# A change to a kernel

A Trainium2 kernel in raw Bass for eight cores. Each change is traced through the code before it is run; then its result is given, and at the end why.

## The inputs

From the reference program:

~~~python
kernel_name = 'mk_conv_seq_d2_conv_nchw64_r2_8c1685'
~~~

The reference program's inputs, by name, type and shape, before any split over the cores:

~~~text
x: float32 [32, 32, 32, 32]
L0_conv_pe_g: float32 [32]
L0_conv_pe_b: float32 [32]
L0_conv_norm1_g: float32 [2, 32]
L0_conv_norm1_b: float32 [2, 32]
L0_conv_qkv_w: float32 [2, 32, 96]
L0_conv_qkv_b: float32 [2, 96]
L0_conv_proj_w: float32 [2, 32, 32]
L0_conv_proj_b: float32 [2, 32]
L0_conv_rpb: float32 [2, 225, 8]
L0_conv_norm2_g: float32 [2, 32]
L0_conv_norm2_b: float32 [2, 32]
L0_conv_fc1_w: float32 [2, 32, 64]
L0_conv_fc1_b: float32 [2, 64]
L0_conv_fc2_w: float32 [2, 64, 32]
L0_conv_fc2_b: float32 [2, 32]
L1_conv_Wg: float32 [16, 32]
L1_conv_bg: float32 [16]
L1_conv_Wz: float32 [32, 16]
L1_conv_bz: float32 [32]
~~~

## The kernel

This version passes the check below. Parts that the changes do not touch are left out, as marked.

~~~python
from contextlib import ExitStack
import numpy as np
import concourse.bass as bass
from concourse import mybir
F32 = mybir.dt.float32
F32R = mybir.dt.float32r
ACT = mybir.ActivationFunctionType
ALU = mybir.AluOpType
AX_X = mybir.AxisListType.X
P = 128
CORES = 8
C, SIDE = 32, 32
QUAD = P // C
IMGS = QUAD
TOK = SIDE * SIDE
WS, SHIFT, NH = 8, 4, 8
HD = C // NH
WTOK = WS * WS
SCALE = HD ** -0.5
HID = 2 * C
CI = C // 2
EPS = 1e-5
HALF = 512
HALVES = TOK // HALF
UNITS0 = (SIDE // WS) * (SIDE // (2 * WS))
GCOL = 32
EXP_AND_LN, GELU = 6, 10
def shape_constants():
# ... lines 29 to 36 left out
    spread = np.zeros((P, QUAD, QUAD, C), f)
    for t in range(QUAD):
        for i in range(QUAD):
            spread[C * t + i, t, i] = 1
    cols["spread"] = spread.reshape(P, QUAD * P)
    cols["eps"] = np.full((P, 1), EPS, f)
    cols["onehot"] = np.tile(np.eye(WTOK, dtype=f), (2, 2))
# ... lines 44 to 53 left out
    ind = np.zeros((P, 4, 2, WTOK), f)
# ... lines 55 to 61 left out
    cols["shift"] = (p[:, None] == (p - x + 16 + x % 16)[None]).astype(f)
    tok = np.arange(WTOK)
    ry, rx = tok // WS >= WS - SHIFT, tok % WS >= WS - SHIFT
    mask = np.zeros((P, 3, WTOK), f)
# ... lines 66 to 68 left out
    cols["mask"] = mask.reshape(P, 3 * WTOK)
    kind_of = 2 * ry + rx
    cls = np.zeros((P, 2, WTOK), f)
    off = np.zeros((P, 3, WTOK), f)
# ... lines 73 to 80 left out
    cols["off"] = off.reshape(P, 3 * WTOK)
# ... lines 82 to 85 left out
    cols["den"] = np.tile(p[:, None] % 32 == CI, (1, C)).astype(f)
# ... lines 87 to 93 left out
def window_pairs():
    y, x = np.divmod(np.arange(WTOK), WS)
    return (y[:, None] - y[None] + WS - 1) * (2 * WS - 1) + x[:, None] - x[None] + WS - 1
def lay_out(w):
# ... lines 98 to 101 left out
    for b in range(2):
        for name, key, at in (("n1g", "norm1_g", 0), ("n1b", "norm1_b", 0), ("n2g", "norm2_g", 0), ("n2b", "norm2_b", 0),
                              ("qb", "qkv_b", 0), ("kb", "qkv_b", C), ("vb", "qkv_b", 2 * C), ("pb", "proj_b", 0),
# ... lines 105 to 123 left out
    biases = np.stack([by_query, by_key], 1).reshape(2, 2, WTOK, NH * WTOK)
    return *beside(cols), biases
def build(nc, x, consts, spans, weights, places, biases, out):
    ctx = ExitStack()
    with ctx:
        def sb(name, shape, dt=F32, where=ctx):
            return where.enter_context(nc.sbuf_tensor(name, shape, dt))
        def sem(name):
            return ctx.enter_context(nc.semaphore(name))
        ps = ctx.enter_context(nc.psum_tensor("ps", [P, 8, HALF], F32))
# ... lines 134 to 136 left out
        def const(name):
            return cst[:, spans[name][0]:spans[name][1]]
        ident, centre = const("ident"), const("centre")
        img4, head8 = const("img4"), const("head8")
        mask = const("mask").rearrange("p (t m) -> p t m", t=3)
# ... lines 142 to 144 left out
        byq = sb("byq", [P, 2, NH * WTOK])
        byk = sb("byk", [P, 2, NH * WTOK])
        bmq = sb("bmq", [P, 4, NH, WTOK], F32R)
        bst = sb("bst", [P, 2, NH * WTOK], F32R)
        sc1 = sb("sc1", [P, 2, 3 * C])
        sc2 = sb("sc2", [P, 2, HID])
        wq = sb("wq", [P, 2, QUAD, C])
        wk = sb("wk", [P, 2, QUAD, C])
        wv = sb("wv", [P, 2, QUAD, C])
        wp = sb("wp", [P, 2, 2, C])
        w1 = sb("w1", [P, 2, 2, QUAD, C])
        w2 = sb("w2", [P, 2, 2, QUAD, C])
        folds = sb("folds", [P, 2, 6])
        def fold(blk, c):
            return folds[:, blk, c:c + 1]
        wg1 = sb("wg1", [P, GCOL])
        wghi = sb("wghi", [P, GCOL], F32R)
        wglo = sb("wglo", [P, GCOL], F32R)
        wgt = sb("wgt", [P, GCOL])
        wgu = sb("wgu", [P, GCOL])
        gw = sb("gw", [P, GCOL], F32R)
        gv = sb("gv", [P, 2, 8, GCOL])
        xq = sb("xq", [P, 2 * IMGS, P])
        hi4 = sb("hi4", [P, TOK], F32R)
        lo4 = sb("lo4", [P, TOK], F32R)
        lop = sb("lop", [P, QUAD, TOK], F32R)
        rop = sb("rop", [P, QUAD, TOK], F32R)
        m16 = sb("m16", [P, 2, 8, 2])
        m8 = sb("m8", [P, 2, 4])
        cr = sb("cr", [4, 2, P], F32R)
        ys = sb("ys", [P, 2, HALF])
        nd2 = sb("nd2", [P, 2, 2 * P])
        rcp = sb("rcp", [P, 2, P])
        tmp = sb("tmp", [P, 2, P])
        res = sb("res", [P, 2, P // SIDE, SIDE])
        sq = sb("sq", [P, HALVES, HALF])
        sd = sb("sd", [P, HALVES, P])
        rs = sb("rs", [P, HALVES, P])
        ge = sb("ge", [P, 2, 2, HALF])
        qm = sb("qm", [P, 2, 4, 2, WTOK], F32R)
        kbx = sb("kbx", [P, 2, 4, NH, WTOK], F32R)
        qx = sb("qx", [P, 2, 2, NH, WTOK])
        keyhot = sb("keyhot", [P, P], F32R)
        cls = sb("cls", [P, P], F32R)
        off = sb("off", [P, 3, WTOK], F32R)
# ... lines 190 to 196 stand in the diff
        mneg = sb("mneg", [P, 2, 32])
        mrow = sb("mrow", [P, 2, 32])
# ... lines 199 to 204 stand in the diff
        s_x = [sem(f"s_x{h}") for h in range(HALVES)]
        s_wts, s_rest, s_bm, s_biask = (
            sem("s_wts"), sem("s_rest"), sem("s_bm"), [sem(f"s_biask{b}") for b in range(2)])
        p_set, p_mask, s_onehot, s_ind, s_gw, s_bq0, s_bk0 = [sem(n) for n in (
            "p_set", "p_mask", "s_onehot", "s_ind", "s_gw", "s_bq0", "s_bk0")]
        s_byk, s_byhi, s_bst = sem("s_byk"), sem("s_byhi"), sem("s_bst")
        s_foldmm, s_fold, s_set = sem("s_foldmm"), sem("s_fold"), sem("s_set")
        s_wset = sem("s_wset")
        (s_cen, s_kept, s_sq, s_var, s_sd, s_rstd, s_bc, s_norm, s_aff, s_f1, s_gelu, s_f2, s_mres) = [
# ... lines 214 to 221 stand in the diff
        n_ops = [sem(f"n_ops{i}") for i in range(QUAD)]
        n_c = [sem(f"n_c{u}") for u in range(HALVES * IMGS)]
        n_first = [sem(f"n_first{n}") for n in range(2)]
        n_xq = [sem(f"n_xq{u}") for u in range(HALVES * IMGS)]
        n_out = [sem(f"n_out{n}") for n in range(2)]
        def after(eng, signal, count):
            if count > 0:
                eng.wait_ge(signal, count)
        def units(n, body):
            for i in range(n):
                body(i // 2, i % 2, lambda off: 0 <= i + off < n)
        varsel = const("varsel")
        spread = const("spread").rearrange("p (t n) -> p t n", t=QUAD)
        def half_cols(t, h):
            return t[:, h * HALF:(h + 1) * HALF]
        def turned(h):
            first = h * HALF + SHIFT * SIDE
            count = min(HALF, TOK - first)
            return [(first, count, 0)] + [(0, HALF - count, count)] * (count < HALF)
        def token_half(n, h):
            return turned(h) if n == 4 else [(h * HALF, HALF, 0)]
        def norm_banks(n, h):
            if h == 0 and n in (2, 4):
                return 2, 2, 2
            if (n, h) == (3, 0):
                return 1, 7, 4
            if (n, h) == (3, 1):
                return 6, 6, 6
            return 2 * h, 2 * h + 1, 4 + h
        def pcen(n, h):
            return ps[:, norm_banks(n, h)[0], :]
        def pvar(n, h):
            return ps[:, norm_banks(n, h)[1], 0:P]
        def pbc(n, h):
            return ps[:, norm_banks(n, h)[2], :]
        def centred(pe, n, h, src):
            for first, count, to in token_half(n, h):
                mm = nc.tensor.matmul(pcen(n, h)[:, to:to + count], centre, src[:, first:first + count], start=True, stop=True)
            mm.then_inc(s_cen[h], 1)
        def variances(pe, n, h):
            pe.wait_ge(s_sq[h], n + 1)
            for t in range(QUAD):
                mm = nc.tensor.matmul(pvar(n, h)[C * t:C * t + C], varsel, sq[:, h, t * P:(t + 1) * P],
                                      start=True, stop=True)
            mm.then_inc(s_var[h], 1)
        def factors(pe, n, h):
            pe.wait_ge(s_rstd[h], n + 1)
            for t in range(QUAD):
                mm = nc.tensor.matmul(pbc(n, h)[:, t * P:(t + 1) * P], spread[:, t], rs[:, h], start=True, stop=True)
            mm.then_inc(s_bc[h], 1)
        def keep_clock(bank, n):
            for _ in range(n):
                nc.tensor.matmul(ps[:, bank, 0:P], centre, centre, start=True, stop=True)
# ... lines 275 to 277 left out
        def deviations(act, n, h):
            act.wait_ge(s_var[h], n + 1)
            nc.scalar.activation(sd[:, h], pvar(n, h), ACT.Ln, bias=const("eps")).then_inc(s_sd[h], 1)
            act.wait_ge(s_sd[h], n + 1)
            nc.scalar.activation(rs[:, h], sd[:, h], ACT.Exp, scale=-0.5).then_inc(s_rstd[h], 1)
        def kept(act, n, h, dst):
            act.wait_ge(s_cen[h], n + 1)
            nc.scalar.activation(half_cols(dst, h), pcen(n, h), ACT.Copy).then_inc(s_kept[h], 1)
# ... lines 286 to 294 left out
            nc.scalar.add_instruction(mybir.InstLoadActFuncSet(name=nc.get_next_instruction_name(), act_func_set_id=number))
        def hidden(h, f):
            return ps[:, 2 + f if h else 3 - f, :]
        def expand(pe, blk, h):
            pe.wait_ge(s_norm[h], 2 * blk + 3)
            for f in range(2):
                nc.tensor.matmul(hidden(h, f), w1[:, blk, f].rearrange("p a b -> p (a b)"),
                                 half_cols(hn, h), start=True, stop=True).then_inc(s_f1[h], 1)
        def gelu(act, blk, h, f):
            act.wait_ge(s_f1[h], 2 * blk + f + 1)
            nc.scalar.activation(ge[:, h, f, :], hidden(h, f), ACT.Gelu,
                                 bias=fold(blk, 4 + f)).then_inc(s_gelu[h], 1)
        def contract(pe, blk, h):
            pe.wait_ge(s_gelu[h], 2 * blk + 2)
            for f in range(2):
                mm = nc.tensor.matmul(ps[:, 4 + h, :], w2[:, blk, f].rearrange("p a b -> p (a b)"), ge[:, h, f, :],
                                      start=(f == 0), stop=(f == 1))
            mm.then_inc(s_f2[h], 1)
        def mlp_residual(dve, blk, h):
            dve.wait_ge(s_f2[h], blk + 1)
            bank = ps[:, 4 + h, :]
            if blk == 1:
                for first, count, to in turned(h):
                    own = xb[:, first:first + count]
                    op = nc.vector.scalar_tensor_tensor(own, bank[:, to:to + count], v("f2b1"), own, ALU.add, ALU.add)
                op.then_inc(s_mres[h], 1)
                return
            bank, from_rows, to_rows = [t.rearrange("p (y x) -> p y x", x=SIDE) for t in (bank, half_cols(xa, h), half_cols(xb, h))]
            for x0, x1, tx in ((SHIFT, SIDE, 0), (0, SHIFT, SIDE - SHIFT)):
                op = nc.vector.scalar_tensor_tensor(to_rows[:, :, tx:tx + x1 - x0], bank[:, :, x0:x1], v("f2b0"),
                                                    from_rows[:, :, x0:x1], ALU.add, ALU.add)
            op.then_inc(s_mres[h], 1)
        def strip(blk, it):
            if blk == 0:
                return [(0, WS, WS * it)]
            if it < SIDE // WS - 1:
                return [(0, WS, WS * it + SHIFT)]
            return [(0, SHIFT, SIDE - SHIFT), (SHIFT, SHIFT, 0)]
        pq = ps[:, 0, 0:P].rearrange("p (w n) -> p w n", w=2)
        pvv = ps[:, 0, P:2 * P].rearrange("p (i g e d) -> p i g e d", i=IMGS, e=2, d=HD)
        pk = ps[:, 0, 2 * P:3 * P].rearrange("p (w n) -> p w n", w=2)
        EXP_BANKS = (1, 4, 5, 7)
# ... lines 337 to 346 stand in the diff
        def masked_kind(u):
            if u < UNITS0:
                return None
            it, k = divmod(u % UNITS0, 2)
            return (1, 2)[k] if it == SIDE // WS - 1 else (None, 0)[k]
        def bias_query_loads(u):
            return 16 * ((0, 0) if u < UNITS0 else (2, 4) if u < 2 * UNITS0 - 2 else (4, 8))[u % 2]
        def pairs(tile, b, a):
            return tile[:, b].rearrange("p (w a) x n -> p w a x n", a=2)[:, :, a]
        def half_of(blk, u):
            return (u % UNITS0 // 2) // 2 if blk == 0 else min(u % UNITS0 // 2, 1)
        def att_tensor(pe, u0, n, mlp, ahead, src):
            blk = u0 // n
            end = u0 + n
            def values(u, b, keyed):
# ... lines 362 to 376 stand in the diff
                if at == 0:
                    pe.wait_ge(a_qm, u + 1)
                    pe.wait_ge(a_kb, 2 * u + 1)
                    after(pe, s_biask[b], bias_query_loads(u))
                if at == 2:
                    pe.wait_ge(a_kb, 2 * u + 2)
                    if u == u0:
                        pe.wait_ge(a_kbd, blk + 1)
                after(pe, a_red, 4 * u + at - 1)
                nc.tensor.matmul(ps[:, 2 + at % 2, :], qm[:, b, t].rearrange("p j n -> p (j n)"),
                                 kbx[:, b, t].rearrange("p h m -> p (h m)"), start=True, stop=True).then_inc(a_mx, 1)
            def exp_scores(u, b):
                pe.wait_ge(a_k32, u + 1)
                pe.wait_ge(a_qx, u + 1)
                after(pe, a_exp, 4 * u)
                for w in range(2):
                    for i in range(IMGS):
                        r = slice(C * i, C * i + C)
                        nc.tensor.matmul(ps[WTOK * w:WTOK * w + WTOK, EXP_BANKS[i], :], k32[r, b, w],
                                         qx[r, b, w].rearrange("p h n -> p (h n)"), start=True, stop=False)
                kind = masked_kind(u)
                for i in range(IMGS):
                    o = ps[:, EXP_BANKS[i], :]
                    nc.tensor.matmul(o, keyhot[:], bst[:, blk], start=False, stop=False)
                    if kind is not None:
                        nc.tensor.matmul(o, cls[:], off[:, kind].unsqueeze(1).broadcast_to([P, NH, WTOK]),
                                         start=False, stop=False)
                    if i == 0:
                        pe.wait_ge(a_mxx, u + 1)
                    nc.tensor.matmul(o, ind[:, i], mxx[:, b].rearrange("p h n -> p (h n)"),
                                     start=False, stop=True).then_inc(a_s, 1)
            def sums(u, b):
# ... lines 409 to 433 stand in the diff
                                              start=True, stop=True)
                mm.then_inc(a_pr, 1)
            values(u0, 0, u0)
            queries_keys(u0, 0)
            ahead(0)
            pe.wait_ge(a_vx, u0 + 1)
            queries_keys(u0 + 1, 1)
            if blk == 0:
                keep_clock(7, 4)
            for at in range(2):
                if blk == 1:
                    pe.wait_ge(s_gelu[1], at + 1)
                max_scores(u0, 0, at)
            ahead(1)
            max_scores(u0, 0, 2)
            max_scores(u0, 0, 3)
            if blk == 0:
                keep_clock(7, 4)
            ahead(2)
            ahead(3)
            if blk == 1:
                pe.wait_ge(s_mres[1], 1)
            for u in range(u0, end):
                b = u % 2
                if u == end - 1:
                    pe.wait_ge(a_red, 4 * end)
                    pe.wait_ge(a_res, u0 + n // 2)
                    centred(pe, mlp, 0, src)
                exp_scores(u, b)
                if u == u0:
                    ahead(4)
                if u + 1 < end:
                    max_scores(u + 1, 1 - b, 0)
                    max_scores(u + 1, 1 - b, 1)
                else:
                    pe.wait_ge(s_kept[0], mlp + 1)
                    variances(pe, mlp, 0)
                if u + 2 < end:
                    queries_keys(u + 2, b)
                if u + 1 < end:
                    max_scores(u + 1, 1 - b, 2)
                if u > u0:
                    denominators(u - 1, 1 - b)
                if u + 1 < end:
                    values(u + 1, 1 - b, min(u + 3, end))
                    max_scores(u + 1, 1 - b, 3)
# ... lines 480 to 487 stand in the diff
            keep_clock(5, 5)
            contract(pe, blk, 0)
            keep_clock(5, 6)
            project(end - 1, 1, end)
        def att_scalar(act, u0, n, mlp, ahead):
            blk = u0 // n
            end = u0 + n
            def queries(u, b):
                act.wait_ge(a_qk, u + 1)
                after(act, a_qm, u - 1)
                after(act, a_qx, u - 1)
                nc.scalar.activation(q32[:, b], pq, ACT.Identity, bias=fold(blk, 0)).then_inc(a_q32, 1)
            def keys(u, b):
                after(act, a_s, 4 * u - 4)
                after(act, a_kb, 2 * u - 2)
                if u == u0 + 2:
                    act.wait_ge(a_kbd, blk + 1)
                nc.scalar.activation(k32[:, b], pk, ACT.Identity, bias=fold(blk, 1)).then_inc(a_k32, 1)
            def max_queries(u, b):
                act.wait_ge(a_q32, u + 1)
                after(act, a_mx, 4 * u - 4)
                for a in range(2):
                    for j in range(2):
                        r = slice(64 * a + C * j, 64 * a + C * j + C)
                        op = nc.scalar.activation(pairs(qm, b, a)[r, :, j], q32[r, b], ACT.Copy)
                op.then_inc(a_qm, 1)
            def exps(u, b, i):
                after(act, a_pv, u - 1)
                act.wait_ge(a_s, 4 * u + i + 1)
                nc.scalar.activation(ex[:, b, i, :], ps[:, EXP_BANKS[i], :], ACT.Exp).then_inc(a_exp, 1)
            def values(u, b):
                act.wait_ge(a_v, u + 1)
                after(act, a_pv, u - 1)
                for w in range(2):
                    r = slice(64 * w, 64 * w + 64)
                    for e in range(2):
                        at = 8 * e + HD * w
                        op = nc.scalar.activation(
                            vx[r, b].rearrange("p i (g e) c -> p i g e c", e=2)[:, :, :, e, at:at + HD],
                            pvv[r, :, :, e], ACT.Copy)
                op.then_inc(a_vx, 1)
# ... lines 529 to 535 stand in the diff
            max_queries(u0, 0)
            ahead(0)
            queries(u0 + 1, 1)
            keys(u0 + 1, 1)
            max_queries(u0 + 1, 1)
            ahead(1)
            ahead(2)
            for u in range(u0, end):
                b = u % 2
                if u == end - 1:
                    squares(act, mlp, 0)
                    kept(act, mlp, 0, hn)
                for i in range(IMGS):
                    exps(u, b, i)
# ... lines 550 to 555 stand in the diff
                    max_queries(u + 2, b)
# ... lines 557 to 562 stand in the diff
            table(EXP_AND_LN)
        def att_vector(dve, u0, n, tokens, mlp, ahead):
            rows = tokens[:].rearrange("p (y x) -> p y x", x=SIDE)
            blk = u0 // n
            end = u0 + n
            def spread(u, b):
                dve.wait_ge(a_q32, u + 1)
                after(dve, a_s, 4 * u - 4)
                nc.vector.tensor_tensor(
                    qx[:, b], q32[:, b].unsqueeze(2).broadcast_to([P, 2, NH, WTOK]),
                    head8.unsqueeze(1).unsqueeze(3).broadcast_to([P, 2, NH, WTOK]), ALU.mult).then_inc(a_qx, 1)
            def first_keys(u):
                dve.wait_ge(a_k32, u + 1)
                after(dve, a_mx, 4 * u)
                r = slice(64, P)
                nc.vector.tensor_tensor(
                    pairs(kbx, 0, 1)[r], k32[r, 0].unsqueeze(2).broadcast_to([64, 2, NH, WTOK]),
                    head8[r].unsqueeze(1).unsqueeze(3).broadcast_to([64, 2, NH, WTOK]), ALU.mult).then_inc(a_kbd, 1)
            def maxima(u, b, at):
                t = TILES[at]
                dve.wait_ge(a_mx, 4 * u + at + 1)
                nc.vector.tensor_reduce(mneg[:, b, NH * t:NH * t + NH],
                                        ps[:, 2 + at % 2, :].rearrange("p (h m) -> p h m", h=NH), AX_X, ALU.max,
                                        negate=True).then_inc(a_red, 1)
            def max_spread(u, b):
                dve.wait_ge(a_red, 4 * u + 4)
                nc.vector.transpose(mrow[:, b], mneg[:, b]).then_inc(a_mt, 1)
                dve.wait_ge(a_mt, u + 1)
                after(dve, a_s, 4 * u - 4)
                nc.vector.tensor_tensor(mxx[:, b].rearrange("p h (s n) -> p (h s) n", s=2),
# ... lines 593 to 604 stand in the diff
                for w in range(2):
                    window = ppr(u)[:, w, :].rearrange("p (r s) -> p r s", s=WS)
                    for r, count, y in strip(blk, it):
                        at = rows[:, y:y + count, 16 * b + 8 * w:16 * b + 8 * w + 8]
                        op = nc.vector.scalar_tensor_tensor(at, window[:, r:r + count], fold(blk, 3), at,
                                                            ALU.add, ALU.add)
                op.then_inc(a_res, 1)
            ahead(0)
            first_keys(u0)
            if blk == 0:
                spread(u0, 0)
            for at in range(4):
                maxima(u0, 0, at)
                if at == 1:
                    ahead(1)
            max_spread(u0, 0)
            if blk == 1:
                spread(u0, 0)
            ahead(2)
            for u in range(u0, end):
                b = u % 2
                if u - 3 >= u0:
# ... lines 627 to 643 stand in the diff
            nc.vector.tensor_tensor(ots[:, 1], nd[:, 1], rden[:, 1], ALU.mult).then_inc(a_ots, 1)
            residual(end - 2)
            mlp_residual(dve, blk, 0)
            residual(end - 1)
# ... lines 648 to 662 stand in the diff
                after(pool, a_mx, 4 * u - 4)
                pool.wait_ge(a_hs, staged)
                after(pool, a_ots, u - 3)
                for a in range(1 if u == u0 else 2):
                    r = slice(64 * a, 64 * a + 64)
                    nc.gpsimd.tensor_tensor(
                        pairs(kbx, b, a)[r], k32[r, b].unsqueeze(2).broadcast_to([64, 2, NH, WTOK]),
                        head8[r].unsqueeze(1).unsqueeze(3).broadcast_to([64, 2, NH, WTOK]), ALU.mult)\
                        .then_inc(a_kb, 2 if u == u0 else 1)
            def normalise(u, b, spreads):
                pool.wait_ge(a_kb, 2 * spreads)
# ... lines 674 to 697 stand in the diff
        set_steps, pool_steps = [0], [0]
        def settle(dve, op):
            set_steps[0] += 1
            op.then_inc(s_set, 1)
            dve.wait_ge(s_set, set_steps[0])
        def pool_settle(pool, op):
            pool_steps[0] += 1
            op.then_inc(p_set, 1)
            pool.wait_ge(p_set, pool_steps[0])
        def pfold(blk):
            return ps[:, 6 + blk, 0:64]
        def fold_product(blk, to, w, vector):
            for i in range(QUAD):
                mm = nc.tensor.matmul(pfold(blk)[C * i:C * i + C, to:to + 1], w, vector, start=True, stop=True)
            return mm
        def fold_tensor(blk):
            nc.tensor.matmul(pfold(blk)[:, 16:16 + C], const("sel")[0:C, :], v(f"rp{blk}")[0:C, :], start=True, stop=True)
            for c in range(3):
                fold_product(blk, c, v(f"rq{blk}")[0:C, c * C:(c + 1) * C], v(f"n1b{blk}")[0:C])
            for f in range(2):
                mm = fold_product(blk, 4 + f, v(f"r1{blk}")[0:C, f * C:(f + 1) * C], v(f"n2b{blk}")[0:C])
            mm.then_inc(s_foldmm, 1)
        def fold_values(pe, blk):
            pe.wait_ge(s_fold, blk + 1)
            fold_product(blk, 8, v(f"rp{blk}")[0:C, :], folds[0:C, blk, 2:3]).then_inc(s_foldmm, 1)
        def fold_vector(dve, blk):
            dve.wait_ge(s_foldmm, blk + 1)
            for j in range(2):
                nc.vector.tensor_scalar(wp[:, blk, j, :], pfold(blk)[:, 16:16 + C], const("jsel")[:, j:j + 1], None, ALU.mult)
            nc.vector.tensor_scalar(fold(blk, 0), pfold(blk)[:, 0:1], v(f"qb{blk}"), SCALE, ALU.add, ALU.mult)
            for c, name in ((1, "kb"), (2, "vb"), (4, "f1b0_"), (5, "f1b1_")):
                op = nc.vector.tensor_scalar(fold(blk, c), pfold(blk)[:, c:c + 1], v(f"{name}{blk}"), None, ALU.add)
            op.then_inc(s_fold, 1)
        def fold_last(dve, blk):
            dve.wait_ge(s_foldmm, blk + 3)
            nc.vector.tensor_scalar(fold(blk, 3), pfold(blk)[:, 8:9], v(f"pb{blk}"), None, ALU.add).then_inc(s_fold, 1)
        def weights_pool(pool, blk):
            nc.gpsimd.tensor_scalar(sc1[:, blk, 0:C], v(f"rq{blk}")[:, 0:C], v(f"n1g{blk}"), SCALE, ALU.mult, ALU.mult)
            nc.gpsimd.tensor_scalar(sc1[:, blk, C:3 * C], v(f"rq{blk}")[:, C:3 * C], v(f"n1g{blk}"), 0.0, ALU.mult, ALU.add)
            pool_settle(pool, nc.gpsimd.tensor_scalar(sc2[:, blk], v(f"r1{blk}"), v(f"n2g{blk}"), 0.0, ALU.mult, ALU.add))
            own = img4.unsqueeze(2).broadcast_to([P, QUAD, C])
            nc.gpsimd.tensor_tensor(wq[:, blk], sc1[:, blk, 0:C].unsqueeze(1).broadcast_to([P, QUAD, C]), own, ALU.mult)
            nc.gpsimd.tensor_tensor(wk[:, blk], sc1[:, blk, C:2 * C].unsqueeze(1).broadcast_to([P, QUAD, C]), own, ALU.mult)
            nc.gpsimd.tensor_tensor(wv[:, blk], sc1[:, blk, 2 * C:3 * C].unsqueeze(1).broadcast_to([P, QUAD, C]), own, ALU.mult)
# ... lines 742 to 747 left out
        def attention_zeros(pool):
            pool_settle(pool, nc.gpsimd.memset(vx[:].rearrange("p b t h e -> p (b t h e)"), 0.0))
            for j in range(2):
                for e in range(2):
                    at = 16 + 8 * e + HD * j
                    op = nc.gpsimd.memset(vx[64 * j:64 * j + 64].rearrange("p b t (g e) c -> p (b t) g e c", e=2)
                                          [:, :, :, e, at:at + HD], 1.0)
            return op
        def attention_onehots(dve):
            settle(dve, nc.vector.memset(qm[:].rearrange("p b t x n -> p (b t x n)").bitcast(F32), 0.0))
            dve.wait_ge(s_const, CONST_LOADED)
            nc.vector.tensor_copy(keyhot[:], const("onehot"))
            for a in range(2):
                other = slice(64 - 64 * a, 128 - 64 * a)
                one = const("onehot")[other].unsqueeze(1).broadcast_to([64, 4, 2 * WTOK])
                op = nc.vector.tensor_copy(
                    qm[other].rearrange("p b (w a) x n -> p (b w) a (x n)", a=2)[:, :, a], one)
            op.then_inc(s_onehot, 1)
        def bias_masked(kind):
# ... lines 767 to 769 left out
            return nc.gpsimd.tensor_tensor(
                to, plain, mask[:, kind].unsqueeze(1).broadcast_to([P, NH, WTOK]), ALU.add)
        def bias_high(act):
            act.wait_ge(s_byk, 64)
            nc.scalar.activation(bst[:], byk[:], ACT.Copy).then_inc(s_byhi, 1)
# ... lines 775 to 777 left out
        def bias_by_query(act):
            act.wait_ge(s_bq0, 32)
            for a in range(2):
                other = slice(64 - 64 * a, 128 - 64 * a)
                op = nc.scalar.activation(
                    kbx[other].rearrange("p b (w a) h m -> p (b w) a (h m)", a=2)[:, :, a],
                    byq[other, 0].unsqueeze(1).broadcast_to([64, 4, NH * WTOK]), ACT.Copy)
            op.then_inc(s_bk0, 1)
        def bias_rows(sp, b, ws, kind):
            for a in range(2):
                other = slice(64 - 64 * a, 128 - 64 * a)
                to = kbx[other].rearrange("p b (w a) h m -> p b a w (h m)", a=2)[:, b, a, ws]
                biases_of = bmq[other, kind].rearrange("p h m -> p (h m)").unsqueeze(1)\
                    .broadcast_to([64, ws.stop - ws.start, NH * WTOK])
                sp.dma_start(to.bitcast(F32), biases_of.bitcast(F32)).then_inc(s_biask[b], 16)
        def value_weights(pool):
            pool_settle(pool, nc.gpsimd.tensor_tensor(wg1[:], v("wg"), const("gone"), ALU.add))
            pool_settle(pool, nc.gpsimd.tensor_copy(wghi[:], wg1[:]))
            pool_settle(pool, nc.gpsimd.tensor_tensor(wglo[:], wg1[:], wghi[:].bitcast(F32), ALU.subtract))
            gp = const("gpart")
# ... lines 798 to 800 left out
        def split(dve, h):
            dve.wait_ge(s_mres[h], 2)
            for first, count, to in turned(h):
                at = h * HALF + to
                op = nc.vector.tensor_copy(hi4[:, at:at + count], xb[:, first:first + count])
            op.then_inc(n_hi, 1)
            dve.wait_ge(n_hi, h + 1)
            for first, count, to in turned(h):
                at = h * HALF + to
                op = nc.vector.tensor_tensor(lo4[:, at:at + count], xb[:, first:first + count],
                                             hi4[:, at:at + count].bitcast(F32), ALU.subtract)
            op.then_inc(n_lo, 1)
# ... lines 813 to 820 left out
        py = ps[:, 6, :]
        pnum, pden = ps[:, 7, 0:P], ps[:, 7, P:2 * P]
        pg = ps[:, 7, 2 * P:4 * P].rearrange("p (m c) -> p m c", m=BLOCKS)
        pm = ps[0:QUEUED, 7, 2 * P:3 * P]
# ... lines 825 to 828 left out
        def one_of(step, every, count):
            i, rest = divmod(step, every)
            return i if rest == 0 and 0 <= i < count else None
# ... lines 832 to 839 left out
        def nl_tensor(pe):
            def max_scores(m):
# ... lines 842 to 848 left out
                scores(ps[:, m % 3, :], lop[0:P - 1], rop[0:P - 1], i, *block_and_half(m)).then_inc(n_mx, 1)
# ... lines 850 to 859 left out
            def values(i):
                pe.wait_ge(n_cr, 2 * i + 1)
                for m in range(BLOCKS):
                    mm = nc.tensor.matmul(pg[:, m, :], lop[:, i, m * P:(m + 1) * P], gw[:], start=True, stop=True)
                mm.then_inc(n_g, 1)
            def exp_scores(e):
# ... lines 866 to 869 left out
                scores(ps[:, 3 + e % 3, :], lop, rop, u // 2, nb, u % 2).then_inc(n_s, 1)
            def sums(u, q):
# ... lines 872 to 875 left out
                for s in range(QUEUED):
                    nb = QUEUED * q + s
                    mm = nc.tensor.matmul(py[C * s:C * s + C, :], gv[:, u // 2 % 2, nb, :], e3[:, nb, :],
                                          start=(q == 0), stop=(q == 1))
                mm.then_inc(n_pv, 1)
            def finish(u):
# ... lines 882 to 886 left out
                for o, w in ((pnum, v("wz")), (pden, const("den"))):
                    for q in range(QUAD):
                        mm = nc.tensor.matmul(o[C * q:C * q + C, :], w, ys[:, u % 2, q * P:(q + 1) * P],
                                              start=True, stop=True)
                mm.then_inc(n_z, 1)
# ... lines 892 to 909 left out
        def add_tokens(engine, u):
            t = tmp[:, u % 2, :].rearrange("p (y x) -> p y x", x=SIDE)
            own = xq[:, u, :].rearrange("p (y x) -> p y x", x=SIDE)
            for x0, x1 in ((0, SIDE - SHIFT), (SIDE - SHIFT, SIDE)):
                tx = (x0 + SHIFT) % SIDE
                op = engine.tensor_tensor(res[:, u % 2, :, tx:tx + x1 - x0], t[:, :, x0:x1], own[:, :, x0:x1], ALU.add)
            return op
        def nl_vector(dve):
            def maxima(m):
# ... lines 919 to 921 left out
                nc.vector.tensor_reduce(m16[:, i % 2, nb, half:half + 1], ps[:, m % 3, :], AX_X,
# ... lines 923 to 930 left out
            def invert_sums(u, part):
                at = part * P // 2
                if part == 0:
                    dve.wait_ge(n_nd, u + 1)
                    after(dve, n_tmp, u - 1)
                nc.vector.reciprocal(rcp[:, u % 2, at:at + P // 2], nd2[:, u % 2, P + at:P + at + P // 2])\
                    .then_inc(n_rcp, 1)
            def finish_last(u):
                dve.wait_ge(n_z, u + 1)
                after(dve, n_tmp, u - 1)
                nc.vector.reciprocal(rcp[:, u % 2, :], pden).then_inc(n_rcp, 1)
# ... lines 942 to 948 left out
            def rest():
                split(dve, 1)
# ... lines 951 to 953 left out
                for step in range(AHEAD - 1, STEPS):
                    if step < SCORES:
                        maxima(step)
                    for part in range(2):
                        if (u := one_of(step - LEAD - FINISH_AT - 1 - 2 * part, BLOCKS, PARTS - 1)) is not None:
                            invert_sums(u, part)
                finish_last(PARTS - 1)
            return maxima, rest
        def nl_scalar(act):
            def shift_rows(u):
                act.wait_ge(n_mt, u + 1)
                nc.scalar.activation(cr[:, u % 2, :], pm, ACT.Copy).then_inc(n_cr, 1)
            def copy_values(i):
                act.wait_ge(n_g, i + 1)
                after(act, n_pv, 4 * (i - 1))
                nc.scalar.activation(gv[:, i % 2], pg, ACT.Copy).then_inc(n_gv, 1)
            def copy_sums(u):
                act.wait_ge(n_pv, 2 * u + 2)
                after(act, n_z, u - 1)
                nc.scalar.activation(ys[:, u % 2, :], py, ACT.Copy).then_inc(n_y, 1)
            def copy_result(u):
                act.wait_ge(n_z, u + 1)
                after(act, n_tmp, u - 1)
                nc.scalar.activation(nd2[:, u % 2, :], ps[:, 7, 0:2 * P], ACT.Copy).then_inc(n_nd, 1)
            act.wait_ge(n_hi, 2)
            for part in ((rop, 0, hi4), (rop, 1, hi4)), ((lop, 0, hi4),):
                first_operands(lambda out, at: nc.scalar.activation(out, at, ACT.Copy), 1, part, n_first[1])
            for step in range(STEPS):
                e = step - LEAD
                if 0 <= e < SCORES:
                    act.wait_ge(n_s, e + 1)
                    after(act, n_pv, e // QUEUED - 1)
                    nc.scalar.activation(e3[:, e % BLOCKS, :], ps[:, 3 + e % 3, :], ACT.Exp).then_inc(n_exp, 1)
# ... lines 987 to 1009 left out
        def nl_sync(sp):
# ... lines 1011 to 1025 left out
            def store(u):
                sp.wait_ge(n_res, u + 1)
                for q in range(QUAD):
                    y = image_rows(u, q)
                    sp.dma_start(out[u // 2, :, y:y + ROWS, :], res[C * q:C * q + C, u % 2]).then_inc(n_out[u % 2], 16)
# ... lines 1031 to 1078 left out
        def _(pool):
# ... lines 1080 to 1085 left out
            def between(u):
                if u == 0:
                    pool.wait_ge(s_bm, 32)
                pool.wait_ge(a_kb, 2 * min(u + 3, UNITS0))
# ... lines 1090 to 1093 left out
            pool.wait_ge(a_ots, UNITS0)
            value_weights(pool)
            pool.wait_ge(s_gw, 1)
            def rows_beside(u):
                tile, i = ((lop, 1.0), (rop, 0.0))[u % 2], u // 2
                if i < IMGS:
                    pool.wait_ge(a_kb, 2 * min(UNITS0 + u + 3, 2 * UNITS0))
                    pool.wait_ge(a_hs, min(UNITS0 + u + 4, 2 * UNITS0))
                    pool.wait_ge(a_ots, UNITS0 + max(u - 1, 0))
# ... lines 1103 to 1107 left out
        def _(pe):
# ... lines 1109 to 1141 left out
            pe.wait_ge(a_res, UNITS0)
# ... lines 1143 to 1165 left out
            pe.wait_ge(a_res, 2 * UNITS0)
# ... lines 1167 to 1182 left out
        def _(act):
# ... lines 1184 to 1200 left out
            nc.scalar.activation(cls[:], const("cls"), ACT.Copy)
            nc.scalar.activation(off[:], const("off").rearrange("p (t n) -> p t n", t=3), ACT.Copy)
            nc.scalar.activation(ind[:], const("ind").rearrange("p (t n) -> p t n", t=4), ACT.Copy).then_inc(s_ind, 1)
# ... lines 1204 to 1237 left out
        def _(dve):
# ... lines 1239 to 1261 left out
            split(dve, 0)
# ... lines 1263 to 1290 left out
~~~

## The check

Each version is built for the chip and then run in the instruction-level simulator with its race detector on. The run must end, and the outputs must be finite and agree with the reference within bounds. A version can fail by a data race, a semaphore race, a deadlock, NaN or inf, wrong values, a read of memory that it has not written, or a refusal by the build. The simulator fills memory that was never written with NaN and refuses most reads of bytes that still belong to an earlier tile. The race detector takes semaphore waits and drains, with what follows from them, as order. Queue order serves between TensorE's matmuls and transposes, except in the row-tile case below; on another engine it does not order a compute instruction's write after an earlier compute instruction's read, whatever the distance. It also counts as data races, when nothing orders them, two engines on one PSUM bank and 32-partition quadrant, reads included; two matmuls from different row tiles of one tiling mode into one bank and quadrant; and two Pool instructions in which different Q7 cores both read or both write the same 16 partitions, the cores being counted from each operand's start partition. A wait on an engine's compute instruction covers its earlier compute instructions. Most reads of SBUF or PSUM bytes last written under another tensor's name are refused, padding included.

## Change 1, to the kernel above

~~~diff
--- before.py
+++ after.py
@@ -190,7 +190,7 @@
         ind = sb("ind", [P, 4, P], F32R)
         vx = sb("vx", [P, 2, 4, NH, 32])
         hn = sb("hn", [P, TOK])
-        hs = sb("hs", [P, 2, P])
+        hs = sb("hs", [P, 3, P])
         q32 = sb("q32", [P, 2, 2, WTOK])
         k32 = sb("k32", [P, 2, 2, WTOK])
         mxx = sb("mxx", [P, 2, NH, WTOK], F32R)
@@ -199,6 +199,7 @@
         ex = sb("ex", [P, 2, 4, HALF])
         e3 = ex[:].rearrange("p b t n -> p (b t) n")
         nd = sb("nd", [P, 2, 4, WTOK])
+        lden = sb("lden", [P, 4 * WTOK])
         rden = sb("rden", [P, 2, 4, WTOK])
         ots = sb("ots", [P, 2, 4, WTOK])
         s_const = sem("s_const")
@@ -214,8 +215,8 @@
             [sem(f"s_{n}{h}") for h in range(HALVES)]
             for n in "cen kept sq var sd rstd bc norm aff f1 gelu f2 mres".split()]
         (a_hs, a_qk, a_v, a_q32, a_k32, a_qm, a_kb, a_qx, a_vx, a_mx, a_red, a_mt, a_mxx, a_s, a_exp,
-         a_pv, a_nd, a_den, a_rden, a_ots, a_pr, a_res, a_kbd) = [sem("a_" + n) for n in (
-             "hs qk v q32 k32 qm kb qx vx mx red mt mxx s exp pv nd den rden ots pr res kbd".split())]
+         a_pv, a_nd, a_den, a_ld, a_rden, a_ots, a_pr, a_res, a_kbd) = [sem("a_" + n) for n in (
+             "hs qk v q32 k32 qm kb qx vx mx red mt mxx s exp pv nd den ld rden ots pr res kbd".split())]
         (n_hi, n_lo, n_mx, n_red, n_m8, n_mt, n_cr, n_g, n_gv, n_s, n_exp, n_pv, n_y, n_z, n_nd, n_rcp, n_tmp,
          n_res, n_zero) = [sem("n_" + n) for n in (
              "hi lo mx red m8 mt cr g gv s exp pv y z nd rcp tmp res zero".split())]
@@ -337,10 +338,7 @@
         TILES = (0, 2, 1, 3)
         def last_of_block(u):
             return u % UNITS0 == UNITS0 - 1
-        def po(u):
-            return ps[:, 7 if last_of_block(u) else 6, 0:256]
-        def pdn(u):
-            return ps[:, 1, 0:256] if last_of_block(u) else ps[:, 6, 256:512]
+        po, pdn = ps[:, 6, 0:256], ps[:, 6, 256:512]
         def ppr(u):
             bank, at = (6, 0) if last_of_block(u) else (0, 3 * P)
             return ps[:, bank, at:at + P].rearrange("p (w n) -> p w n", w=2)
@@ -362,15 +360,15 @@
                 pe.wait_ge(a_hs, u + 1)
                 pe.wait_ge(a_k32, keyed)
                 after(pe, a_vx, u)
-                nc.tensor.matmul(ps[:, 0, P:2 * P], hs[:, b, :], wv[:, blk].rearrange("p i c -> p (i c)"),
+                nc.tensor.matmul(ps[:, 0, P:2 * P], hs[:, u % 3, :], wv[:, blk].rearrange("p i c -> p (i c)"),
                                  start=True, stop=True).then_inc(a_v, 1)
             def queries_keys(u, b):
                 pe.wait_ge(a_hs, u + 1)
                 after(pe, a_k32, u)
                 after(pe, a_vx, min(u - 1, end) if u > u0 + 1 else u)
                 after(pe, a_res, u - 4)
-                nc.tensor.matmul(ps[:, 0, 0:P], wq[:, blk].rearrange("p i c -> p (i c)"), hs[:, b, :], start=True, stop=True)
-                nc.tensor.matmul(ps[:, 0, 2 * P:3 * P], wk[:, blk].rearrange("p i c -> p (i c)"), hs[:, b, :],
+                nc.tensor.matmul(ps[:, 0, 0:P], wq[:, blk].rearrange("p i c -> p (i c)"), hs[:, u % 3, :], start=True, stop=True)
+                nc.tensor.matmul(ps[:, 0, 2 * P:3 * P], wk[:, blk].rearrange("p i c -> p (i c)"), hs[:, u % 3, :],
                                  start=True, stop=True).then_inc(a_qk, 1)
             def max_scores(u, b, at):
                 t = TILES[at]
@@ -409,25 +407,21 @@
                 pe.wait_ge(a_exp, 4 * u + 4)
                 pe.wait_ge(a_vx, u + 1)
                 after(pe, a_nd, u)
-                after(pe, a_rden, u - 1)
+                after(pe, a_ld, u)
                 for i in range(IMGS):
                     for e in range(2):
                         for g in range(4):
                             h = 2 * g + e
-                            mm = nc.tensor.matmul(po(u)[32 * g:32 * g + 32, WTOK * i:WTOK * i + WTOK], vx[:, b, i, h, :],
+                            mm = nc.tensor.matmul(po[32 * g:32 * g + 32, WTOK * i:WTOK * i + WTOK], vx[:, b, i, h, :],
                                                   ex[:, b, i, WTOK * h:WTOK * h + WTOK], start=(e == 0), stop=(e == 1))
                 mm.then_inc(a_pv, 1)
             def denominators(u, b):
                 pe.wait_ge(a_nd, u + 1)
-                if not last_of_block(u):
-                    after(pe, a_rden, u)
-                nc.tensor.matmul(pdn(u), const("shift"), nd[:, b].rearrange("p i n -> p (i n)"),
+                nc.tensor.matmul(pdn, const("shift"), nd[:, b].rearrange("p i n -> p (i n)"),
                                  start=True, stop=True).then_inc(a_den, 1)
             def project(u, b, valued):
                 pe.wait_ge(a_ots, u + 1)
                 pe.wait_ge(a_vx, valued)
-                if last_of_block(u):
-                    pe.wait_ge(a_rden, u)
                 for w in range(2):
                     for i in range(IMGS):
                         mm = nc.tensor.matmul(ppr(u)[C * i:C * i + C, w, :], wp[:, blk, w, :], ots[:, b, i, :],
@@ -480,8 +474,8 @@
                 sums(u, b)
                 if u - 2 >= u0:
                     project(u - 2, b, min(u + 2, end))
+            denominators(end - 1, 1)
             factors(pe, mlp, 0)
-            denominators(end - 1, 1)
             expand(pe, blk, 0)
             pe.wait_ge(a_res, end - 2)
             project(end - 2, 0, end)
@@ -529,7 +523,15 @@
             def sums_copy(u, b):
                 act.wait_ge(a_pv, u + 1)
                 after(act, a_ots, u - 1)
-                nc.scalar.activation(nd[:, b].rearrange("p i n -> p (i n)"), po(u), ACT.Copy).then_inc(a_nd, 1)
+                nc.scalar.activation(nd[:, b].rearrange("p i n -> p (i n)"), po, ACT.Copy).then_inc(a_nd, 1)
+            def invert_sums(u, b):
+                act.wait_ge(a_den, u + 1)
+                after(act, a_rden, u)
+                nc.scalar.activation(lden[:], pdn, ACT.Ln).then_inc(a_ld, 1)
+                act.wait_ge(a_ld, u + 1)
+                after(act, a_ots, u - 1)
+                nc.scalar.activation(rden[:, b].rearrange("p i n -> p (i n)"), lden[:], ACT.Exp, scale=-1.0)\
+                    .then_inc(a_rden, 1)
             queries(u0, 0)
             keys(u0, 0)
             values(u0, 0)
@@ -550,6 +552,8 @@
                 if u + 2 < end:
                     queries(u + 2, b)
                     keys(u + 2, b)
+                if u > u0:
+                    invert_sums(u - 1, 1 - b)
                 if u + 1 < end:
                     values(u + 1, 1 - b)
                 if u + 2 < end:
@@ -557,6 +561,7 @@
                 if u == end - 1:
                     deviations(act, mlp, 0)
                 sums_copy(u, b)
+            invert_sums(end - 1, 1)
             table(GELU)
             for f in range(2):
                 gelu(act, blk, 0, f)
@@ -593,12 +598,6 @@
                                         mrow[:, b].unsqueeze(1).broadcast_to([P, 2 * NH, 32]),
                                         const("hsel").unsqueeze(2).broadcast_to([P, 2 * NH, 32]),
                                         ALU.mult).then_inc(a_mxx, 1)
-            def reciprocals(u, b):
-                dve.wait_ge(a_den, u + 1)
-                if u + 2 < end:
-                    dve.wait_ge(a_nd, u + 2)
-                after(dve, a_ots, u - 1)
-                nc.vector.reciprocal(rden[:, b].rearrange("p i n -> p (i n)"), pdn(u)).then_inc(a_rden, 1)
             def residual(u):
                 it, b = divmod(u - u0, 2)
                 dve.wait_ge(a_pr, u + 1)
@@ -627,17 +626,13 @@
                     residual(u - 3)
                 if u == u0:
                     ahead(3)
-                if u - 2 >= u0:
-                    reciprocals(u - 2, b)
                 if u + 1 < end:
                     spread(u + 1, 1 - b)
                     for at in range(4):
                         maxima(u + 1, 1 - b, at)
                     max_spread(u + 1, 1 - b)
-            reciprocals(end - 2, 0)
             residual(end - 3)
             normalised(dve, mlp, 0, hn)
-            reciprocals(end - 1, 1)
             dve.wait_ge(a_rden, end)
             dve.wait_ge(a_nd, end)
             dve.wait_ge(a_ots, end - 1)
@@ -648,15 +643,17 @@
         def att_pool(pool, u0, n, normed, norm, between):
             rows = normed[:].rearrange("p (y x) -> p y x", x=SIDE)
             blk = u0 // n
-            def stage(u, b, it):
+            def stage(u, it, keyed):
                 pool.wait_ge(s_norm[half_of(blk, u)], norm + 1)
-                after(pool, a_qk, u - 1)
-                after(pool, a_v, u - 1)
+                pool.wait_ge(a_kb, keyed)
+                after(pool, a_qk, u - 2)
+                after(pool, a_v, u - 2)
+                x = 16 * (u % 2)
                 for w in range(2):
-                    window = hs[:, b, 64 * w:64 * w + 64].rearrange("p (r s) -> p r s", s=WS)
+                    window = hs[:, u % 3, 64 * w:64 * w + 64].rearrange("p (r s) -> p r s", s=WS)
                     for r, count, y in strip(blk, it):
                         op = nc.gpsimd.tensor_copy(window[:, r:r + count],
-                                                   rows[:, y:y + count, 16 * b + 8 * w:16 * b + 8 * w + 8])
+                                                   rows[:, y:y + count, x + 8 * w:x + 8 * w + 8])
                 op.then_inc(a_hs, 1)
             def spread(u, b, staged):
                 pool.wait_ge(a_k32, u + 1)
@@ -674,24 +671,23 @@
                 pool.wait_ge(a_rden, u + 1)
                 pool.wait_ge(a_nd, u + 1)
                 nc.gpsimd.tensor_tensor(ots[:, b], nd[:, b], rden[:, b], ALU.mult).then_inc(a_ots, 1)
-            stage(u0, 0, 0)
-            stage(u0 + 1, 1, 0)
+            stage(u0, 0, 2 * u0)
+            stage(u0 + 1, 0, 2 * u0)
             spread(u0, 0, u0 + 2)
             spread(u0 + 1, 1, u0 + 2)
-            pool.wait_ge(a_kb, 2 * u0 + 4)
-            stage(u0 + 2, 0, 1)
+            stage(u0 + 2, 1, 2 * u0 + 4)
             def unit(i, k, inside):
                 u = u0 + 2 * i + k
                 last = u0 + n
+                keyed = 2 * min(u + 2, last)
                 if inside(-2):
-                    normalise(u - 2, k, u + 2 if inside(1) else last)
+                    normalise(u - 2, k, min(u + 2, last))
+                if inside(3):
+                    stage(u + 3, i + 1 + k, keyed)
+                if inside(2):
+                    spread(u + 2, k, min(u + 4, last))
                 else:
-                    pool.wait_ge(a_kb, 2 * u + 4)
-                if inside(2):
-                    spread(u + 2, k, u + 3)
-                if inside(3):
-                    pool.wait_ge(a_kb, 2 * u + 6)
-                    stage(u + 3, 1 - k, i + 1 + k)
+                    pool.wait_ge(a_kb, keyed)
                 between(u - u0)
             units(n, unit)
             normalise(u0 + n - 2, 0, u0 + n)
~~~

### Trace

1. Hunks in order.
 - `hs` grows from 2 to 3 slots (+512 bytes per partition).
 - New `lden` of 4*64 fp32 (+1024 bytes) and a new semaphore `a_ld`.
 - `po`/`pdn` are fixed in bank 6, columns 0:256 and 256:512, also for the last unit (formerly banks 7 and 1).
 - PE reads `hs[:, u % 3, :]`.
 - `sums` waits `a_ld` u in place of `a_rden` u-1; `denominators` and `project` lose their `a_rden` waits.
 - After the loop `denominators(end - 1, 1)` goes ahead of `factors`.
 - ACT gains `invert_sums` (Ln, then Exp with scale -1); DVE loses `reciprocals`.
 - Pool: `stage` gets a slot u%3, a `keyed` wait and waits at u-2, and is placed before `spread`.

2. Space. The printed tiles sum to about 177 KB per partition; `xa` and `xb` add 8 KB. The widths of constants and weights are partly hidden, but the visible ones are around ten KB. The limit is 208 KiB and growth is 1.5 KB, so this is not a threat.

3. Do the three slots of `hs` line up? UNITS0 = 4*2 = 8, so the blocks are 0..7 and 8..15. `stage(3)` writes slot 0, last read by unit 0; its waits are `a_qk` >= 1 and `a_v` >= 1, which are unit 0's matmuls. `stage(8)` writes slot 2, last used by unit 5, and waits for 6. `stage(15)` writes slot 0, used by 12, and waits for 13. All three PE reads use u % 3, and `a_hs` u+1 precedes them. The strip: unit i,k stages u+3 with i+1+k; for i=0, k=0 that is unit 3, it 1; k=1 gives unit 4, it 2. `x = 16 * (u % 2)` matches.

4. `stage(u0, 0, 2 * u0)` makes `pool.wait_ge(a_kb, 0)` in block 0. A wait for 0 is met at once; `values(u0, 0, u0)` on PE likewise issues `wait_ge(a_k32, 0)` in printed code, so the builder takes it.

5. Pool core overlap. `spread` with r = 64..127 has core 0 on partitions 64..79, while a full-width op has core 4 there, so both directions need a wait. Unit u=2, block 0: spreads 0..3 are issued, count 8. `normalise(0)` waits `a_kb` 8; `stage(5)` waits keyed = 2*min(4, 8) = 8; `spread(4)` waits `a_hs` 6, which is stage 5, and `a_ots` 1, which is normalise 0. Then `between` waits `a_kb` 10. Unit 0: stage(3) waits 4, spread(2) waits `a_hs` 4. Unit 5: no stage(8); spread(7) waits `a_hs` 8, all stages, and `a_ots` 4, normalise(3). Units 6, 7: keyed 16, all spreads. Block 1's first stage waits 16. `rows_beside` waits `a_hs` u+4, now issued in the same unit before it. No gap in the printed part; the `between` body is left out, but `stage` now sits between it and the following spread in more units than before.

6. Bank 6, PE against ACT. `sums(u)` waits `a_nd` u (copy of u-1 finished) and `a_ld` u (Ln of u-1 finished). `denominators(u)` waits `a_nd` u+1, so the copy of u is over; the Ln of u-1 was already waited for in `sums(u)`. ACT's Ln waits `a_den` u+1, and the next PE write of bank 6 is `sums(u+1)`. For unit 7, `denominators(7)` waits `a_nd` 8, and `project(7)` writes bank 6 after `a_ots` 8, which DVE gives after `a_rden` 8, hence after the Ln. In block 1 `pe.wait_ge(a_res, UNITS0)` covers DVE's last read of bank 6.

7. Does norm (3,1), also in bank 6, meet `sums(8)`? `queries_keys(10)` comes earlier on PE and waits `a_hs` 11; `stage(10)` has half 1 and waits `s_norm[1]` >= 4. So that norm is finished. Banks 1 and 7 lose a user only.

8. `lden` and `rden`. `invert_sums(u)`: `after(act, a_rden, u)` orders the Ln write behind the previous Exp read; `act.wait_ge(a_ld, u + 1)` orders the Exp behind its Ln. `rden[b]` is rewritten after `a_ots` u-1, the product of u-2. At u=9 that is `a_ots` 8, DVE's last product. Each semaphore has one writer engine here. `nd[b]`: PE reads it in `denominators(u-2)`; `sums_copy(u)` waits `a_ots` u-1, which follows `a_rden`, `a_ld` and `a_den` of that unit.

9. What did the removed DVE block order? `normalise(u)` writes `ots[:, b]`, read by `project(u-2)`, and has no `a_pr` wait. Formerly the order ran through DVE: `residual` (waiting `a_pr`) before `reciprocals`. Does a path remain? `a_rden` u+1 comes from ACT after `a_den` u+1. On PE `project(u-2)` ends unit u and `denominators(u)` is in unit u+1, so the increment covers it. For the last unit, DVE writes `ots[:, 1]`; `project(5)` stands in the loop before `denominators(7)`, and residual(end-3) waited `a_pr` too. The order survives.

10. DVE's own write after read: `mrow[b]` of unit u is rewritten at u+2; `dve.wait_ge(a_red, 4u+8)` in unit u+1's `max_spread` covers the earlier read. No reciprocal wait was needed.

11. Deadlock, middle trip u=4. PE `denominators(3)` waits `a_nd` 4, ACT's unit 3. Before it PE needs `a_qm` 6 (ACT unit 3), `a_hs` 7 (Pool unit 3), `a_red` 21 (DVE unit 4), `a_res` 2. ACT `invert_sums(3)` waits `a_den` 4 and `a_ots` 2; Pool's `normalise(1)` in unit 3 needs `a_rden` 2, ACT unit 2. `values(5)` on PE waits `a_k32` 7, ACT's `keys(6)`, which precedes the inversion. `sums(4)` waits `a_ld` 4, met. Pool's `spread(6)` needs `a_k32` 7 and `a_mx` 20, PE unit 3.
 Tail: ACT's `deviations` and `sums_copy(7)` precede `invert_sums(7)`; PE issues `denominators(7)` before `factors`, needing only `a_nd` 8. Reversing nothing else, no cycle. First trip: u=0 has no inversion and `a_ld` 0 is skipped.

12. Operands and values. ACT may read PSUM. Ln and Exp share one table set, as the Trainium skill says on ScalarE table sets, and `table(GELU)` comes after the last inversion. Can Ln see zero or a numerator? `shift` takes source row base+16+x%16, and `vx` is 1 at 16+8e+4j..+3 for e, j in 0..1, all of rows 16..31. Every `pdn` element is thus a positive exponential sum with the maximum subtracted. exp(-ln d) is 1/d within table error, small in finite terms.

13. Overwriting `hn`: `kept` at u=end-1 follows `centred`, which on PE comes after the previous block's `expand`, the matmuls that read `hn`. Closed.

14. Weighing: nothing printed yields a fault. The riskiest access is Pool's write of `ots` without the DVE chain, closed by `act.wait_ge(a_den, u + 1)` with PE's `project(u-2)` ahead of it; next is the shared bank 6, closed by `after(pe, a_ld, u)`. The forecast is a pass, with residual doubt over left-out lines.

Verdict before the run: it passes the check (chance of passing: 86 in 100).

### Result

The version failed with a data race.

~~~text
PsumBankConflict: PSUM bank conflict (core 0): PE WRITE(ps) and the earlier DVE READ(ps) both use PSUM bank 0, partitions 0-31, and nothing orders them: the earlier instruction is DVE instruction #94 and engine PE is only synchronized with DVE instructions through #92.
Prior Instruction I-4048 : DVE TensorScalarPtr out=[dt.float32@xa_set+520:[[1024, 128], [32, 8], [1, 8]]] in=[dt.float32@ps_set+448:[[4096, 128], [1, 64]], dt.float32@folds_set+3:[[12, 128], [1, 1]], dt.float32@xa_set+520:[[1024, 128], [32, 8], [1, 8]]] op0=AluOpType.add reverse0=False op1=AluOpType.add reverse1=False apply_transpose=False is_tensor_scalar_addr=False is_scalar_tensor_tensor=True is_tensor_tensor_scan=False negate_second_output=False  update:S[a_res]++1
Current Instruction I-1399 :  PE Matmult wait:S[a_vx]>=8 out=[dt.float32@ps_set+384:[[4096, 32], [1, 64]]] in=[dt.float32@ots_set+256:[[512, 128], [1, 64]], dt.float32@wp_set:[[128, 128], [1, 32]]] start_tensor_calc=True stop_tensor_calc=True tile_size=(128, 32) tile_position=(0, 0) 
~~~

## Trying a fix

PE's matmul, with `a_vx` >= 8 and the second slot of `ots`, is `project(5)` in block 0's last trip. DVE's read at 448, which updates `xa` at 520 (row 16, column 8), is `residual(4)`, its #94; PE is ordered only through #92. Formerly `a_ots` 6 implied `a_rden` 6, from `reciprocals(5)`, which followed `residual(4)` on DVE. The change moved `a_rden` to ACT and cut that chain. In trips with a unit u+2, `queries_keys` waits for `a_res` u-2; at u=6, `max_scores(7)` waits for a maximum issued after `residual(3)`. The last trip has neither, in block 1 likewise. The repair must give `project(u - 2)` a wait for `residual(u - 3)`: `a_res` u-2, at its loop call. The tail's `project(end - 2)` already waits for `a_res` end-2, and `project(end - 1)` uses bank 6.

~~~diff
--- before.py
+++ after.py
@@ -474,4 +474,5 @@
                 sums(u, b)
                 if u - 2 >= u0:
+                    after(pe, a_res, u - 2)
                     project(u - 2, b, min(u + 2, end))
             denominators(end - 1, 1)
~~~

At u=7 the wait is `a_res` 5, which `residual(4)` supplies; at u=15 it is 13, from `residual(12)`. Each needs only the projection of the previous trip and DVE work that PE has already fed, so no cycle arises. Earlier trips already have that order. No space or count changes. The remaining risk is another order that the removed `reciprocals` supplied to left-out code; none shows in the printed lines, so a pass is likely. Chance of passing: 87 in 100.

The patched version passed the check.

The pass confirms that the added order closes the reported race and that no second fault shows; the patched version was not run on a chip. `after(pe, a_res, u - 2)` cures the fault. It gives up only the overlap of `project(u - 2)` with `residual(u - 3)` in each block's last trip; earlier trips had that order. The block 1 wait was not tested alone. The printed code shows no other place to mend.

## Why change 1 failed

The deciding rule is the check's: two engines on one PSUM bank and 32-partition quadrant must be ordered, reads included. `ppr` gives every unit but a block's last the same region, so `project(u)` must follow `residual(u - 1)`. Before the change that order came from DVE's queue, `residual(u - 3)` ahead of `reciprocals(u - 2, b)`, and reached PE through `a_rden` and `a_ots`.

The Trainium skill's PSUM page calls such an overlap a hardware collision with wrong data. `project(5)` can also overwrite columns 448 to 511 unread, so a chip would be exposed too (not run).

The trace in hindsight. Step 9 fell short. It asked what the removed DVE block had ordered, followed only `ots[:, b]`, and closed with "The order survives.", which holds for `ots[:, b]` alone. No step visited PE's write of `ppr(u)` against DVE's read of `ppr(u-1)`. Step 6 traced bank 6 alone, although `project` normally writes bank 0; the wait that `project` lost in the diff concerned only the last unit, in bank 6. Step 8's "Each semaphore has one writer engine here" is also untrue of `a_ots`, which Pool raises and, for a block's last unit, DVE; DVE's wait for `a_ots` `end - 1` and, between the blocks, Pool's wait for `a_ots` `UNITS0` keep those counts in order, so this did no harm.

The printed code was enough. `bank, at = (6, 0) if last_of_block(u) else (0, 3 * P)` gives one region with no double buffer. In PE's trip 7 the highest count asked of `a_res` is the 4 of `pe.wait_ge(a_res, u0 + n // 2)`, against the 5 required, and the `if u + 1 < end` guards remove the `a_red` waits that cover the middle trips. The patched version asks for exactly 5 there. Step 14's "nothing printed yields a fault" is therefore false, and the `ots` write that it named as the riskiest access was not the fault.

To carry over. When a semaphore's producer moves to another engine, list every earlier access of the old engine that the increment also covered, PSUM reads included, and recount each one in the last trip, where guarded calls and their waits drop out.
